# A change to a kernel

A Trainium2 kernel in raw Bass for eight cores. Each change is traced through the code before it is run; then its result is given, and at the end why.

## The inputs

From the reference program:

~~~python
kernel_name = 'mk_sandwich_d1_jaxref_4096_1839da'
def setup_inputs(seed: int = 0):
    np.random.seed(seed)
    _w = jnp.asarray
    def _L0_attn_setup():
        import math
        import jax, jax.numpy as jnp
        import numpy as np
        NUM_HEADS = 32
        HIDDEN = 4096
        HEAD_DIM = HIDDEN // NUM_HEADS
        NEG_INF = -1e+30
        def _alibi_slopes(n: int) -> jnp.ndarray:
            cp2 = 2 ** math.floor(math.log2(n))
            base = 2.0 ** (-2.0 ** (-(math.log2(cp2) - 3)))
            slopes = base ** np.arange(1, cp2 + 1, dtype=np.float64)
            if cp2 != n:
                extra_base = 2.0 ** (-2.0 ** (-(math.log2(2 * cp2) - 3)))
                rem = min(cp2, n - cp2)
                extra = extra_base ** np.arange(1, 1 + 2 * rem, 2, dtype=np.float64)
                slopes = np.concatenate([slopes, extra])
            return jnp.asarray(slopes, dtype=jnp.float32)
        key = jax.random.key(seed)
        k1, k2, k3 = jax.random.split(key, 3)
        B, S = (2, 2048)
        hidden_states = jax.random.normal(k1, (B, S, HIDDEN), dtype=jnp.float32)
        Wqkv = jax.random.normal(k2, (HIDDEN, NUM_HEADS * HEAD_DIM + 2 * HEAD_DIM), dtype=jnp.float32) * 0.02
        Wo = jax.random.normal(k3, (HIDDEN, HIDDEN), dtype=jnp.float32) * 0.02
        return {'hidden_states': hidden_states, 'Wqkv': Wqkv, 'Wo': Wo}
    _L0_attn_in = _L0_attn_setup()
    def _L0_ffn_setup():
        import jax, jax.numpy as jnp
        import numpy as np
        import math
        D = 4096
        TOKENS = (4, 2048)
        P = 0.8
        def conn_dense(kernel, x):
            w = jnp.where(kernel, jnp.asarray(1.0, x.dtype), jnp.asarray(-1.0, x.dtype))
            return x @ w
        def ei_dense(x, kernel, scale, p):
            in_dim = x.shape[-1]
            ne = round(in_dim * p)
            x_exc = x[..., :ne]
            x_inh = x[..., ne:]
            xx = jnp.concatenate([x_exc, -p / (1.0 - p) * x_inh], axis=-1)
            return scale * conn_dense(kernel, xx)
        key = jax.random.key(seed)
        ks = jax.random.split(key, 4)
        x = jax.random.normal(ks[0], (*TOKENS, D), dtype=jnp.float32)
        k0 = jax.random.bernoulli(ks[1], 0.5, (D, D))
        k1 = jax.random.bernoulli(ks[2], 0.5, (D, D))
        k2 = jax.random.bernoulli(ks[3], 0.5, (D, D))
        s = jnp.asarray(1.0 / math.sqrt(D), dtype=jnp.float32)
        return {'x': x, 'k0': k0, 's0': s, 'k1': k1, 's1': s, 'k2': k2, 's2': s}
    _L0_ffn_in = _L0_ffn_setup()
    _d = {
        "L0_attn_hidden_states": _L0_attn_in["hidden_states"],
        "L0_attn_Wqkv": _L0_attn_in["Wqkv"],
        "L0_attn_Wo": _L0_attn_in["Wo"],
        "L0_ffn_k0": _L0_ffn_in["k0"],
        "L0_ffn_s0": _L0_ffn_in["s0"],
        "L0_ffn_k1": _L0_ffn_in["k1"],
        "L0_ffn_s1": _L0_ffn_in["s1"],
        "L0_ffn_k2": _L0_ffn_in["k2"],
        "L0_ffn_s2": _L0_ffn_in["s2"],
    }
    _x0 = _d["L0_attn_hidden_states"]
    _d["L0_attn_hidden_states"] = jax.random.normal(jax.random.fold_in(jax.random.key(seed), 1), (8, 2048, 4096), dtype=_x0.dtype)
    del _x0
    return _d
~~~

## The kernel

This version passes the check below. Parts that the changes do not touch are left out, as marked.

~~~python
import math
import contextlib
import numpy as np
import ml_dtypes
import concourse.bass as bass
import concourse.mybir as mybir
from concourse.bass_utils import run_bass_kernel_spmd
F32 = mybir.dt.float32
BF16 = mybir.dt.bfloat16
U8 = mybir.dt.uint8
AF = mybir.ActivationFunctionType
ALU = mybir.AluOpType
D = 4096
S = 2048
NH = 32
HD = 128
NE = 3277
TB = 512
NB = 4
EPS = 1e-5
SCALE = float(np.float32(HD ** -0.5))
NEG = -1e30
# ... lines 23 to 29 stand in the diff
    return [float(np.float32(base ** (h + 1))) for h in range(NH)]
SLOPES = _slopes()
def _tier(h):
    if h < 4:
        return 64
    if h < 8:
        return 128
    if h < 12:
        return 256
    return 512
def _subtiles(h, qq, kt):
    qs = max(0, kt * 128 - qq * 512)
    T = _tier(h)
    qg0 = qq * 512 + qs
    qg_end = (qq + 1) * 512
    subs = []
    q = qg0
    while q < qg_end:
        q_hi = min(qg_end, (q // T + 1) * T)
        subs.append((q - qg0, q_hi - q, kt * 128 - (q_hi - 1)))
        q = q_hi
    return qs, 512 - qs, subs
def _plan_ebias():
    cols = {}
    for h in range(NH):
        for qq in range(4):
            for kt in range(4 * qq + 4):
                for _, _, delta in _subtiles(h, qq, kt)[2]:
                    cols.setdefault((h, delta), len(cols))
    tab = np.zeros((128, max(1, len(cols))), dtype=np.float32)
    p = np.arange(128, dtype=np.float64)
    for (h, delta), c in cols.items():
        tab[:, c] = (SLOPES[h] * (p + delta)).astype(np.float32)
    return cols, tab
EB_COLS, EB_TAB = _plan_ebias()
ORDER = [("qkv", 0), ("wo", 0),
         ("qkv", 1), ("f1", 0), ("f2", 0), ("f3", 0), ("wo", 1),
         ("qkv", 2), ("f1", 1), ("f2", 1), ("f3", 1), ("wo", 2),
         ("qkv", 3), ("f1", 2), ("f2", 2), ("wo", 3), ("f3", 2),
         ("f1", 3), ("f2", 3), ("f3", 3)]
LN_AT = {("wo", 0): [(0, 1)], ("qkv", 1): [(1, 0)], ("wo", 1): [(0, 2)],
         ("qkv", 2): [(1, 1)], ("wo", 2): [(0, 3)], ("qkv", 3): [(1, 2)],
         ("f3", 2): [(1, 3)]}
LN2_AT = {("wo", 1): 0, ("wo", 2): 1, ("f1", 3): 2}
ATT_AT = {("f1", 0): 1, ("f1", 1): 2, ("f1", 2): 3}
QKV_ORDER = [32, 33] + list(range(32))
NTILES = {"qkv": 34, "wo": 32, "f1": 32, "f2": 32, "f3": 32}
BASE, AFFB, EVAB, EVDB = {}, {}, {}, {}
_n = _a = _ea = _ed = 0
for _st in ORDER:
    BASE[_st], AFFB[_st], EVAB[_st], EVDB[_st] = _n, _a, _ea, _ed
    _n += NTILES[_st[0]]
    _a += 32 if _st[0] in ("f1", "f2", "f3") else 0
    _ea += NTILES[_st[0]] if _st[0] in ("qkv", "wo", "f3") else 0
    _ed += 32 if _st[0] in ("f1", "f2") else 0
NT_ALL = _n
LNI = {(0, 0): 0}
for _st in ORDER:
    for _l in LN_AT.get(_st, []):
        LNI[_l] = len(LNI)
XUSE = [(0, 0, tl) for tl in range(4)]
for _st in ORDER:
    if _st in LN2_AT:
        XUSE += [(2, LN2_AT[_st], tl) for tl in range(4)]
    for _k, _i in LN_AT.get(_st, []):
        XUSE += [(_k, _i, tl) for tl in range(4)]
XUSE += [(2, 3, tl) for tl in range(4)]
XI = {use: n for n, use in enumerate(XUSE)}
N1 = {use: n for n, use in enumerate([x for x in XUSE if x[0] == 1])}
N2 = {use: n for n, use in enumerate([x for x in XUSE if x[0] == 2])}
RQ = {}
for _tl in range(4):
    RQ["x", 0, 0, _tl] = len(RQ)
for _st in ORDER:
    if _st[0] == "qkv" and _st[1] > 0:
        RQ["y", _st[1] - 1] = len(RQ)
    if _st == ("f3", 2):
        RQ["y", 3] = len(RQ)
    if _st in LN2_AT:
        RQ["f", LN2_AT[_st]] = len(RQ)
    for _k, _i in LN_AT.get(_st, []):
        for _tl in range(4):
            RQ["x", _k, _i, _tl] = len(RQ)
RQ["f", 3] = len(RQ)
# ... lines 114 to 129 stand in the diff
    ATT_BASE[_i] = _j
    _j += len(att_steps(_i))
def diag_count(i):
    return sum(NH * 4 for _ in range(i))
def t_slots(stage):
    if stage in LN2_AT:
        return [15 + 5 * tl for tl in range(4)], [13 + 5 * tl for tl in range(4)]
    return [6 + 6 * tl for tl in range(4)], [4 + 6 * tl for tl in range(4)]
def build_program():
    nc = bass.Bass("TRN2", target_bir_lowering=False)
    x_h = nc.dram_tensor("x", [S, D], F32, kind="ExternalInput").ap()
    wq_h = nc.dram_tensor("wq", [34, 128, D], F32, kind="ExternalInput").ap()
    wo_h = nc.dram_tensor("wo", [32, 128, D], F32, kind="ExternalInput").ap()
    k_h = [nc.dram_tensor(f"k{n}", [32, 128, D], U8, kind="ExternalInput").ap()
# ... lines 144 to 150 stand in the diff
    eb_h = nc.dram_tensor("ebias", [128, EB_TAB.shape[1]], F32,
                          kind="ExternalInput").ap()
    x1_h = nc.dram_tensor("x1sp", [S, D], F32, kind="Internal").ap()
    out_h = nc.dram_tensor("out", [S, D], F32, kind="ExternalOutput").ap()
    ctx = contextlib.ExitStack()
    def sbt(name, shape, dt):
        return ctx.enter_context(nc.sbuf_tensor(name, shape, dt))
    Xb = sbt("Xb", [128, 32 * TB], BF16)
    Qb = sbt("Qb", [128, 32 * TB], BF16)
# ... lines 160 to 174 stand in the diff
    sv1 = sbt("sv1", [1, 4], F32)
    svec = sbt("svec", [128, 12], F32)
    cst = sbt("cst", [128, 2], F32)
    bnx = sbt("bnx", [128, 8, 6], F32)
    mvx = sbt("mvx", [128, 2, 2], F32)
    lnx = sbt("lnx", [128, 4], F32)
    rsx = sbt("rsx", [128, 2], F32)
    bny = sbt("bny", [128, 4, 8, 6], F32)
    mvy = sbt("mvy", [128, 4, 2], F32)
    rsy = sbt("rsy", [128, 4], F32)
    c1 = sbt("c1", [128, 4, 4], F32)
    bnf = sbt("bnf", [128, 4, 8, 6], F32)
    mvf = sbt("mvf", [128, 4, 2], F32)
    rsf = sbt("rsf", [128, 4], F32)
    cc = sbt("cc", [128, 4], F32)
    cm = sbt("cm", [128, 4], F32)
# ... lines 191 to 197 stand in the diff
    sIni = sem("sIni")
    sW = [sem(f"sW{n}") for n in range(NS)]
    sAff = sem("sAff")
    sTile = sem("sTile")
    sEvA = sem("sEvA")
    sEvD = sem("sEvD")
    sST = sem("sST")
# ... lines 205 to 210 stand in the diff
    sZN = sem("sZN")
    sTr = sem("sTr")
    sTev = sem("sTev")
    sXL = [sem("sXL0"), sem("sXL1")]
    sX1 = sem("sX1")
    sX1S = [sem("sX1S0"), sem("sX1S1")]
    sO2 = sem("sO2")
    sOUT = [sem("sOUT0"), sem("sOUT1")]
    def fm(buf, c):
        return buf[:, c * TB:(c + 1) * TB]
    def tm(buf, tl, lo, hi):
        return buf[:, tl * D + lo:tl * D + hi]
    def t_dst(buf, r, tl):
        return buf[:, :].rearrange("p (c n) -> p c n", n=TB)[
            :, r * 8:r * 8 + 8, tl * 128:(tl + 1) * 128]
    LN_DST = {0: Xb, 1: Vx}
    def ln_dst(kind, i):
        return Qb if (kind, i) == (1, 3) else LN_DST[kind]
    class Once:
        def __init__(self, e):
            self.e = e
            self.seen = {}
        def wait_ge(self, s, v):
            if v > self.seen.get(id(s), 0):
                self.seen[id(s)] = v
                self.e.wait_ge(s, v)
    with ctx:
# ... lines 238 to 256 stand in the diff
                v.tensor_scalar(svec[:, 4:6], svec[:, 0:2], 2.0, None, ALU.mult)
                v.tensor_scalar(svec[:, 6:7], svec[:, 2:3], 1.0, None, ALU.mult)
                v.tensor_scalar(svec[:, 7:9], svec[:, 0:2], 2.0 * EI, None, ALU.mult)
        with nc.Block() as blk:
            @blk.gpsimd
            def _(gp):
                for stage in ORDER:
                    kind, i = stage
                    for p in range(NTILES[kind]):
                        n = BASE[stage] + p
                        if kind == "qkv":
                            src = wq_h[QKV_ORDER[p]]
                        elif kind == "wo":
                            src = wo_h[p]
                        else:
                            src = k_h[("f1", "f2", "f3").index(kind)][p]
                        if n >= NS:
                            gp.wait_ge(sTile, n - NS + 1)
                        gp.dma_start(out=wst[:, n % NS, :], in_=src
# ... lines 276 to 279 left out
            def _(sy):
                for u, use in enumerate(XUSE):
                    kind, i, tl = use
                    row = i * TB + tl * 128
                    src = x1_h if kind == 2 else x_h
                    for hf in range(2):
# ... lines 286 to 293 left out
                        sy.dma_start(out=xf[:, hf * 2048:(hf + 1) * 2048],
                                     in_=src[row:row + 128,
# ... lines 296 to 308 left out
                                         in_=xf[:, hf * 2048:(hf + 1) * 2048]
                                         ).then_inc(sOUT[hf], 16)
            @blk.tensor
            def _(t):
                tw = Once(t)
                free = {}
                def bank(b):
                    if b in free:
                        tw.wait_ge(*free[b])
                    return pb[b]
                def weight(stage, p):
                    n = BASE[stage] + p
                    if stage[0] in ("f1", "f2", "f3"):
                        tw.wait_ge(sAff, AFFB[stage] + p + 1)
# ... lines 323 to 349 stand in the diff
                    h, kt = steps[j]
                    qs, wd, _ = _subtiles(h, i, kt)
                    g = ATT_BASE[i] + j
                    tw.wait_ge(sEvA, EVAB["qkv", i] + 2 + h + 1)
                    bank(S0 + g % 2)
                    t.matmul(pb[S0 + g % 2][:, 0:wd],
                             KT[:, kt * 128:(kt + 1) * 128],
                             Qb[:, h * TB + qs:(h + 1) * TB],
                             start=True, stop=True).then_inc(sST, 1)
                    free[S0 + g % 2] = (sEXP, g + 1)
                def transposes(kind, i, tl):
                    L = 4 * LNI[kind, i] + tl
                    tw.wait_ge(sZN, L + 1)
                    for r in range(4):
                        b = T0 + r % 2
                        bank(b)
                        for c in range(8):
                            m = t.transpose(pt[b][:, c, :],
                                            zn[:, (r * 8 + c) * 128:
                                               (r * 8 + c + 1) * 128], idt[:])
                        m.then_inc(sTr, 1)
                        free[b] = (sTev, 4 * L + r + 1)
                def beside(stage, p):
                    for kind, i in LN_AT.get(stage, []):
                        for tl, slot in enumerate(t_slots(stage)[0]):
                            if slot == p:
                                transposes(kind, i, tl)
                def feature_major(stage, src, due, ai, off, fo):
                    kind, i = stage
                    for p in range(NTILES[kind]):
                        w = weight(stage, p)
                        b = (BASE[stage] + p) % 2
                        bank(b)
                        if fo == 33 and p == 1:
                            for tl in range(4):
                                for c in range(32):
                                    m = t.matmul(
                                        pb[b][:, tl * 128:(tl + 1) * 128],
                                        src[:, c * TB + tl * 128:
                                            c * TB + tl * 128 + 128],
                                        w[:, c * 128:(c + 1) * 128],
                                        start=(c == 0), stop=(c == 31))
                        else:
                            for c in range(32):
                                if kind == "f2" and p == 0 and c >= 29:
                                    tw.wait_ge(sEvD, EVDB["f1", i] + c + 1)
                                m = t.matmul(pb[b][:, :],
                                             w[:, c * 128:(c + 1) * 128],
# ... lines 398 to 407 stand in the diff
                        else:
                            free[b] = (sEvD, EVDB[stage] + p + 1)
                        beside(stage, p)
                def token_major(stage, src):
                    kind, i = stage
                    for s in range(8):
                        for g in range(4):
                            p = 4 * s + g
# ... lines 416 to 422 stand in the diff
                                b = (4 * s + tl) % 6
                                if g == 0:
                                    bank(b)
                                for ii in range(8):
                                    c = g * 8 + ii
                                    m = t.matmul(
                                        pb[b][:, :],
                                        src[:, c * TB + tl * 128:
                                            c * TB + tl * 128 + 128],
                                        w[:, ii * 512:(ii + 1) * 512],
                                        start=(c == 0), stop=(c == 31))
# ... lines 434 to 461 stand in the diff
                        token_major(stage, Vx)
            @blk.vector
            def _(v):
                vw = Once(v)
                done = {"aff": 0}
                def affine_to(kidx):
                    while done["aff"] < kidx:
                        a = done["aff"]
                        st = [x for x in ORDER if x[0] in ("f1", "f2", "f3")
                              and AFFB[x] <= a < AFFB[x] + 32][0]
                        n = BASE[st] + a - AFFB[st]
                        vw.wait_ge(sW[n % NS], 16 * (n // NS + 1))
                        v.tensor_scalar(wst[:, n % NS, :], wst[:, n % NS, :],
                                        2.0, -1.0, ALU.mult, ALU.add
# ... lines 476 to 486 left out
                def normalise(use):
                    kind, i, tl = use
                    L = 4 * LNI[kind, i] + tl
                    vw.wait_ge(sRs, RQ["x", kind, i, tl] + 1)
                    if L > 0:
                        vw.wait_ge(sTr, 4 * L)
                    v.tensor_scalar(zn[:, :], xf[:, :], mvx[:, L % 2, 0:1],
                                    rsx[:, L % 2:L % 2 + 1],
                                    ALU.subtract, ALU.mult).then_inc(sZN, 1)
                def ln0(i):
                    for tl in range(4):
                        use = (0, i, tl)
                        vw.wait_ge(sXL[0], 16 * (XI[use] + 1))
                        vw.wait_ge(sXL[1], 16 * (XI[use] + 1))
# ... lines 501 to 504 left out
                def ln1(i):
                    vw.wait_ge(sRs, RQ["y", i] + 1)
                    v.scalar_tensor_tensor(c1[:, i, :], mvy[:, :, 0], -1.0,
                                           rsy[:, :], ALU.mult, ALU.mult)
                    for tl in range(4):
                        use = (1, i, tl)
                        for hf in range(2):
                            vw.wait_ge(sXL[hf], 16 * (XI[use] + 1))
                            lo, hi = hf * 2048, (hf + 1) * 2048
                            v.scalar_tensor_tensor(
                                xf[:, lo:hi], tm(Ub, tl, lo, hi),
                                rsy[:, tl:tl + 1], xf[:, lo:hi],
                                ALU.mult, ALU.add).then_inc(sX1, 1)
# ... lines 518 to 523 left out
                def ln2(i):
                    vw.wait_ge(sRs, RQ["f", i] + 1)
                    v.scalar_tensor_tensor(cm[:, :], mvf[:, :, 0], -1.0,
                                           rsf[:, :], ALU.mult, ALU.mult)
# ... lines 528 to 530 left out
                    for tl in range(4):
                        for hf in range(2):
                            vw.wait_ge(sXL[hf], 16 * (XI[2, i, tl] + 1))
                            lo, hi = hf * 2048, (hf + 1) * 2048
                            v.scalar_tensor_tensor(
                                xf[:, lo:hi], tm(Xb, tl, lo, hi),
                                rsf[:, tl:tl + 1], xf[:, lo:hi],
                                ALU.mult, ALU.add)
                            v.drain()
                            v.tensor_scalar(xf[:, lo:hi], xf[:, lo:hi],
                                            cc[:, tl:tl + 1], None, ALU.add
                                            ).then_inc(sO2, 1)
                            yield
                def att_mask(i, j):
                    steps = att_steps(i)
                    if j < len(steps):
                        h, kt = steps[j]
                        g = ATT_BASE[i] + j
                        if kt >= 4 * i:
                            vw.wait_ge(sST, g + 1)
                            v.tensor_tensor(pb[S0 + g % 2][:, 0:128],
                                            pb[S0 + g % 2][:, 0:128],
# ... lines 553 to 566 stand in the diff
                    ps = pb[(BASE[stage] + p) % 2]
                    if p < 26:
                        m = v.tensor_scalar(fm(dst, p), ps[:, :],
                                            svec[:, 4 + layer:5 + layer], 0.0,
                                            ALU.mult, ALU.max)
                        if p == 25:
                            v.drain()
                            m = v.tensor_scalar(fm(dst, p), fm(dst, p), cs[:, 0:1],
                                                None, ALU.mult)
                    else:
                        m = v.tensor_scalar(fm(dst, p), ps[:, :],
                                            svec[:, 7 + layer:8 + layer], 0.0,
                                            ALU.mult, ALU.min)
                    m.then_inc(sEvD, 1)
                def slice_stats(stage, s, src, st):
                    for tl in range(4):
                        vw.wait_ge(sEvA, EVAB[stage] + 4 * s + tl + 1)
                        v.bn_stats(st[:, tl, s, :], tm(src, tl, s * 512, (s + 1) * 512))
                def whole_stats(st, mv):
                    v.drain()
                    for tl in range(4):
                        m = v.bn_aggr(mv[:, tl, :],
                                      st[:, tl, :, :].rearrange("p a b -> p (a b)"))
# ... lines 590 to 609 stand in the diff
                        dst = Ub if kind == "f1" else Vx
                        affine_to(AFFB[stage] + 2)
# ... lines 612 to 627 stand in the diff
                        if stage in LN2_AT:
                            sides.append(ln2(LN2_AT[stage]))
                        for k, li in LN_AT.get(stage, []):
                            sides.append(ln0(li) if k == 0 else ln1(li))
                        if kind == "f3":
                            affine_to(AFFB[stage] + 2)
                        for s in range(8):
                            for g in range(4):
                                if kind == "f3":
                                    affine_to(min(AFFB[stage] + 4 * s + g + 3,
                                                  AFFB[stage] + 32))
                                if g == 1 and s > 0:
                                    slice_stats(stage, s - 1, src, st)
                                p = 4 * s + g
# ... lines 642 to 644 left out
                                for side in sides:
                                    if next(side, 1) is None:
                                        break
                        for side in sides:
                            for _ in side:
                                pass
                        slice_stats(stage, 7, src, st)
                        whole_stats(st, mv)
                for _ in ln2(3):
                    pass
            @blk.scalar
            def _(s):
                sw = Once(s)
                def rstd(key, var, dst):
# ... lines 659 to 662 left out
                    s.activation(dst, lnx[:, 0:n], AF.Exp, scale=cst[:, 1:2]
# ... lines 664 to 668 left out
                def t_evac(kind, i, tl):
                    L = 4 * LNI[kind, i] + tl
                    for r in range(4):
                        sw.wait_ge(sTr, 4 * L + r + 1)
                        s.activation(t_dst(ln_dst(kind, i), r, tl),
                                     pt[T0 + r % 2][:, :, :], AF.Identity
                                     ).then_inc(sTev, 1)
                def beside(stage, p):
                    for kind, i in LN_AT.get(stage, []):
# ... lines 678 to 682 left out
                                rstd_row(kind, i, tl)
                def exps(i, j):
                    h, kt = att_steps(i)[j]
                    qs, wd, subs = _subtiles(h, i, kt)
                    g = ATT_BASE[i] + j
                    sw.wait_ge(sST, g + 1)
                    if kt >= 4 * i:
                        sw.wait_ge(sMSK, diag_count(i) + 4 * h + kt - 4 * i + 1)
                    sw.wait_ge(sPV, g - 3)
                    for off, w, delta in subs:
                        col = EB_COLS[h, delta]
                        m = s.activation(PT[:, g % 4, off:off + w],
                                         pb[S0 + g % 2][:, off:off + w],
                                         AF.Exp, bias=eb[:, col:col + 1], scale=SCALE)
                    m.then_inc(sEXP, 1)
# ... lines 698 to 711 stand in the diff
                            if p == 0:
                                m = s.activation(KT[:, i * TB:(i + 1) * TB],
# ... lines 714 to 720 stand in the diff
                                m = s.activation(fm(Qb, p - 2), ps[:, :], AF.Identity)
                            m.then_inc(sEvA, 1)
                            if p == 0 and i > 0:
                                rstd(("y", i - 1), mvy[:, :, 1], rsy[:, :])
                            beside(stage, p)
                        if i == 0:
                            for j in range(120, 128):
                                exps(0, j)
# ... lines 729 to 742 stand in the diff
                            for g in range(4):
                                p = 4 * sl + g
                                if g == 3:
                                    sw.wait_ge(sTile, BASE[stage] + p + 1)
                                    for tl in range(4):
                                        b = (4 * sl + tl) % 6
                                        if kind == "wo":
                                            m = s.activation(
                                                tm(dst, tl, sl * 512, sl * 512 + 512),
                                                pb[b][:, :], AF.Identity)
                                        else:
                                            m = s.activation(
                                                tm(dst, tl, sl * 512, sl * 512 + 512),
                                                pb[b][:, :], AF.Identity,
                                                scale=svec[:, 6:7])
                                        m.then_inc(sEvA, 1)
                                if p == 0 and stage in LN2_AT:
                                    rstd(("f", LN2_AT[stage]), mvf[:, :, 1], rsf[:, :])
                                if p == 0 and stage == ("f3", 2):
                                    rstd(("y", 3), mvy[:, :, 1], rsy[:, :])
                                beside(stage, p)
                rstd(("f", 3), mvf[:, :, 1], rsf[:, :])
# ... lines 765 to 778 stand in the diff
        w.reshape(32, 128, nf, 128).transpose(2, 1, 0, 3)).reshape(nf, 128, D)
def _by_slices(w):
    return np.ascontiguousarray(
        w.reshape(4, 8, 128, 8, 512).transpose(3, 0, 2, 1, 4)).reshape(32, 128, D)
def kernel(L0_attn_hidden_states, L0_attn_Wqkv, L0_attn_Wo,
           L0_ffn_k0, L0_ffn_s0, L0_ffn_k1, L0_ffn_s1, L0_ffn_k2, L0_ffn_s2):
    x = np.ascontiguousarray(np.asarray(L0_attn_hidden_states, dtype=np.float32))
    wq = _by_features(np.asarray(L0_attn_Wqkv, dtype=np.float32))
    wo = _by_slices(np.asarray(L0_attn_Wo, dtype=np.float32))
    k0 = _by_features(np.asarray(L0_ffn_k0).view(np.uint8))
    k1 = _by_features(np.asarray(L0_ffn_k1).view(np.uint8))
    k2 = _by_slices(np.asarray(L0_ffn_k2).view(np.uint8))
    sv = np.zeros((1, 4), dtype=np.float32)
# ... lines 792 to 801 stand in the diff
    out = np.stack([r["out"] for r in res.results], axis=0)
    return out.astype(np.float32)
~~~

## The check

Each version is built for the chip and then run in the instruction-level simulator with its race detector on. The run must end, and the outputs must be finite and agree with the reference within bounds. A version can fail by a data race, a semaphore race, a deadlock, NaN or inf, wrong values, a read of memory that it has not written, or a refusal by the build. The simulator fills memory that was never written with NaN and refuses most reads of bytes that still belong to an earlier tile.

## Change 1, to the kernel above

~~~diff
--- before.py
+++ after.py
@@ -23,7 +23,8 @@
 EI = -4.0
 NS = 4
 S0, S1 = 2, 3
-PV0, DN0 = 4, 6
+PV0 = 4
+VW = 132
 T0 = 6
 def _slopes():
     base = 2.0 ** (-2.0 ** (-(math.log2(32) - 3)))
@@ -114,16 +115,29 @@
 def att_steps(i):
     return [(h, kt) for h in range(NH) for kt in range(4 * i + 4)]
 def att_due(i):
-    out = {}
+    steps, turn, move = {}, {}, {}
     n = len(att_steps(i))
-    if i == 0:
-        for j in range(n):
-            out.setdefault((4 + j // 4, 2 * (j % 4) + 1), []).append(j)
-        return out
-    for j in range(n):
-        m = j * 506 // n
-        out.setdefault((m // 8, m % 8), []).append(j)
-    return out
+    for j in range(n + 2):
+        if i == 0:
+            at = 8 * (4 + j // 4) + 2 * (j % 4) + 1
+        else:
+            at = j * 500 // (n + 2)
+        steps.setdefault((at // 8, at % 8), []).append(j)
+        h = head_end(i, j - 2)
+        if h is not None:
+            m = at + 2
+            while m % 8 not in (3, 5):
+                m += 1
+            turn.setdefault((m // 8, m % 8), []).append(h)
+            move.setdefault((m // 8, m % 8 + 2), []).append(h)
+    return steps, turn, move
+def head_end(i, j):
+    steps = att_steps(i)
+    if 0 <= j < len(steps) and steps[j][1] == 4 * i + 3:
+        return steps[j][0]
+    return None
+LATE0 = {123: (29, 0), 127: (30, 1), 130: (31, T0)}
+NO_ATT = ({}, {}, {})
 ATT_BASE = {}
 _j = 0
 for _i in range(4):
@@ -144,7 +158,6 @@
            for n in range(3)]
     sv_h = nc.dram_tensor("svals", [1, 4], F32, kind="ExternalInput").ap()
     id_h = nc.dram_tensor("ident", [128, 128], BF16, kind="ExternalInput").ap()
-    on_h = nc.dram_tensor("ones128", [128, 128], BF16, kind="ExternalInput").ap()
     onr_h = nc.dram_tensor("onesrow", [1, 128], F32, kind="ExternalInput").ap()
     tri_h = nc.dram_tensor("tri", [128, 128], F32, kind="ExternalInput").ap()
     cs_h = nc.dram_tensor("cs", [128, 1], F32, kind="ExternalInput").ap()
@@ -160,15 +173,15 @@
     Ub = sbt("Ub", [128, 32 * TB], BF16)
     Vx = sbt("Vx", [128, 32 * TB], BF16)
     KT = sbt("KT", [128, S], BF16)
-    Vb = sbt("Vb", [128, 16, 128], BF16)
+    Vb = sbt("Vb", [128, 16, VW], BF16)
     wst = sbt("wst", [128, NS, D], BF16)
     xf = sbt("xf", [128, D], F32)
     zn = sbt("zn", [128, D], BF16)
     PT = sbt("PT", [128, 4, TB], BF16)
-    DR = sbt("DR", [128, TB], F32)
+    At = sbt("At", [128, 2, 4, 128], BF16)
+    rc = sbt("rc", [128, 4], F32)
     eb = sbt("eb_sb", [128, EB_TAB.shape[1]], F32)
     idt = sbt("idt", [128, 128], BF16)
-    on1 = sbt("on1", [128, 128], BF16)
     onr = sbt("onr", [1, 128], F32)
     tri = sbt("tri_sb", [128, 128], F32)
     cs = sbt("cs_sb", [128, 1], F32)
@@ -191,7 +204,7 @@
     pb = [ctx.enter_context(nc.psum_tensor(f"pb{n}", [128, 512], F32))
           for n in range(8)]
     pt = {n: pb[n].ap().bitcast(BF16).rearrange("p (c n) -> p c n", n=128)
-          for n in (T0, T0 + 1)}
+          for n in (0, 1, T0, T0 + 1)}
     def sem(name):
         return ctx.enter_context(nc.semaphore(name))
     sCon = sem("sCon")
@@ -205,6 +218,8 @@
     sMSK = sem("sMSK")
     sEXP = sem("sEXP")
     sPV = sem("sPV")
+    sNM = sem("sNM")
+    sAT = sem("sAT")
     sATe = sem("sATe")
     sMv = sem("sMv")
     sRs = sem("sRs")
@@ -238,19 +253,20 @@
         with nc.Block() as blk:
             @blk.sync
             def _(sy):
-                for dst, src in ((idt[:], id_h), (on1[:], on_h), (onr[:], onr_h),
+                for dst, src in ((idt[:], id_h), (onr[:], onr_h),
                                  (tri[:], tri_h), (cs[:], cs_h), (eb[:], eb_h),
                                  (sv1[:], sv_h)):
                     sy.dma_start(out=dst, in_=src).then_inc(sCon, 16)
             @blk.tensor
             def _(t):
-                t.wait_ge(sCon, 7 * 16)
+                t.wait_ge(sCon, 6 * 16)
                 t.matmul(pb[0][:, 0:4], onr[:, :], sv1[0:1, 0:4],
                          start=True, stop=True).then_inc(sIni, 1)
             @blk.vector
             def _(v):
                 v.memset(cst[:, 0:1], EPS)
                 v.memset(cst[:, 1:2], -0.5)
+                v.memset(Vb[:, :, 128:129], 1.0)
                 v.wait_ge(sIni, 1)
                 v.tensor_scalar(svec[:, 0:4], pb[0][:, 0:4], 1.0, None, ALU.mult)
                 v.drain()
@@ -323,27 +339,33 @@
                     else:
                         tw.wait_ge(sW[n % NS], 16 * (n // NS + 1))
                     return wst[:, n % NS, :]
-                def pv_den(i, j):
+                def pv(i, j):
                     h, kt = att_steps(i)[j]
                     qs, wd, _ = _subtiles(h, i, kt)
                     g = ATT_BASE[i] + j
                     hh = i * NH + h
-                    last = kt == 4 * i + 3
-                    if kt == 0:
-                        bank(DN0 + hh % 2)
-                        bank(PV0 + hh % 2)
                     tw.wait_ge(sEXP, g + 1)
-                    t.matmul(pb[DN0 + hh % 2][:, qs:512], on1[:, :],
-                             PT[:, g % 4, 0:wd], start=(kt == 0), stop=last)
-                    t.matmul(pb[PV0 + hh % 2][:, qs:512], Vb[:, kt, :],
-                             PT[:, g % 4, 0:wd], start=(kt == 0), stop=last
-                             ).then_inc(sPV, 1)
-                    if last:
-                        free[DN0 + hh % 2] = (sATe, 2 * hh + 1)
-                        free[PV0 + hh % 2] = (sATe, 2 * hh + 2)
+                    for q in range(qs // 128, 4):
+                        if kt == 0:
+                            bank(PV0 + q)
+                        m = t.matmul(pb[PV0 + q][:, 0:129],
+                                     PT[:, g % 4, q * 128 - qs:q * 128 - qs + 128],
+                                     Vb[:, kt, 0:129],
+                                     start=(kt == 0), stop=(kt == 4 * i + q))
+                        if kt == 4 * i + q:
+                            free[PV0 + q] = (sNM, 4 * hh + q + 1)
+                    m.then_inc(sPV, 1)
+                def att_transpose(i, h, b):
+                    hh = i * NH + h
+                    tw.wait_ge(sNM, 4 * hh + 4)
+                    bank(b)
+                    for q in range(4):
+                        m = t.transpose(pt[b][:, q, :], At[:, hh % 2, q, :], idt[:])
+                    m.then_inc(sAT, 1)
+                    free[b] = (sATe, hh + 1)
                 def att(i, j):
                     if j >= 2:
-                        pv_den(i, j - 2)
+                        pv(i, j - 2)
                     steps = att_steps(i)
                     if j >= len(steps):
                         return
@@ -398,10 +420,12 @@
                                              fm(src, c),
                                              start=(c == 0), stop=(c == 31))
                                 if c % 4 == 3 and c < 31:
-                                    for j in due.get((off + p, c // 4), []):
+                                    for j in due[0].get((off + p, c // 4), []):
                                         att(ai, j)
+                                    for h in due[1].get((off + p, c // 4), []):
+                                        att_transpose(ai, h, 1 - b)
                         m.then_inc(sTile, 1)
-                        for j in due.get((off + p, 7), []):
+                        for j in due[0].get((off + p, 7), []):
                             att(ai, j)
                         if kind == "qkv":
                             free[b] = (sEvA, EVAB[stage] + p + 1)
@@ -416,7 +440,7 @@
                             w = weight(stage, p)
                             if s == 0:
                                 if kind == "wo":
-                                    tw.wait_ge(sATe, 2 * (i * NH + 8 * (g + 1)))
+                                    tw.wait_ge(sATe, i * NH + 8 * (g + 1))
                                 else:
                                     tw.wait_ge(sEvD, EVDB["f2", i] + 8 * (g + 1))
                             for tl in range(4):
@@ -434,28 +458,29 @@
                                 if g == 3:
                                     free[b] = (sEvA, EVAB[stage] + 4 * s + tl + 1)
                             m.then_inc(sTile, 1)
+                            if stage == ("wo", 0) and p == 0:
+                                att_transpose(0, *LATE0[130])
                             beside(stage, p)
                 for tl in range(4):
                     transposes(0, 0, tl)
-                due, ai = {}, None
+                due, ai = NO_ATT, None
                 for stage in ORDER:
                     kind, i = stage
                     if kind == "qkv":
                         tw.wait_ge(sTev, 16 * (LNI[0, i] + 1))
-                        feature_major(stage, Xb, att_due(0) if i == 0 else {}, 0, 0, 33)
+                        feature_major(stage, Xb, att_due(0) if i == 0 else NO_ATT, 0, 0, 33)
                         if i == 0:
                             for j in range(120, 130):
                                 att(0, j)
+                                if j in LATE0:
+                                    att_transpose(0, *LATE0[j])
                     elif kind == "f1":
                         tw.wait_ge(sTev, 16 * (LNI[1, i] + 1))
                         ai = ATT_AT.get(stage)
-                        due = att_due(ai) if ai else {}
+                        due = att_due(ai) if ai else NO_ATT
                         feature_major(stage, ln_dst(1, i), due, ai, 0, 0)
                     elif kind == "f2":
                         feature_major(stage, Ub, due, ai, 32, 0)
-                        if ai:
-                            for j in range(2):
-                                att(ai, len(att_steps(ai)) + j)
                     elif kind == "wo":
                         token_major(stage, Qb)
                     else:
@@ -553,14 +578,22 @@
                                             tri[:], ALU.add).then_inc(sMSK, 1)
                     if j >= 2:
                         h, kt = steps[j - 2]
-                        if kt == 4 * i + 3:
-                            hh = i * NH + h
+                        q = kt - 4 * i
+                        hh = i * NH + h
+                        if q == 0 and hh >= 2:
+                            vw.wait_ge(sAT, hh - 1)
+                        if q >= 0:
                             vw.wait_ge(sPV, ATT_BASE[i] + j - 1)
-                            v.reciprocal(DR[:, :], pb[DN0 + hh % 2][:, :]
-                                         ).then_inc(sATe, 1)
+                            v.reciprocal(rc[:, q:q + 1], pb[PV0 + q][:, 128:129])
                             v.drain()
-                            v.tensor_tensor(fm(Qb, h), pb[PV0 + hh % 2][:, :],
-                                            DR[:, :], ALU.mult).then_inc(sATe, 1)
+                            v.tensor_scalar(At[:, hh % 2, q, :], pb[PV0 + q][:, 0:128],
+                                            rc[:, q:q + 1], None, ALU.mult
+                                            ).then_inc(sNM, 1)
+                def att_move(i, h, b):
+                    vw.wait_ge(sAT, i * NH + h + 1)
+                    v.tensor_scalar(fm(Qb, h).rearrange("p (q n) -> p q n", n=128),
+                                    pt[b][:, 0:4, :], 1.0, None, ALU.mult
+                                    ).then_inc(sATe, 1)
                 def hidden(stage, dst, p):
                     vw.wait_ge(sTile, BASE[stage] + p + 1)
                     layer = ("f1", "f2").index(stage[0])
@@ -590,20 +623,30 @@
                     m.then_inc(sMv, 1)
                 for _ in ln0(0):
                     pass
-                due, ai = {}, None
+                due, ai = NO_ATT, None
                 for stage in ORDER:
                     kind, i = stage
                     if kind == "qkv":
                         if i == 0:
-                            for j in range(130):
-                                att_mask(0, j)
+                            due = att_due(0)
+                            for p in range(34):
+                                for e in range(8):
+                                    for j in due[0].get((p, e), []):
+                                        att_mask(0, j)
+                                    for h in due[2].get((p, e), []):
+                                        att_move(0, h, 1 - (BASE[stage] + p) % 2)
+                            for j in range(120, 131):
+                                if j < 130:
+                                    att_mask(0, j)
+                                if j in LATE0:
+                                    att_move(0, *LATE0[j])
                         else:
                             for _ in ln1(i - 1):
                                 pass
                     elif kind in ("f1", "f2"):
                         if kind == "f1":
                             ai = ATT_AT.get(stage)
-                            due = att_due(ai) if ai else {}
+                            due = att_due(ai) if ai else NO_ATT
                         side = ln2(LN2_AT[stage]) if stage in LN2_AT else iter(())
                         off = 0 if kind == "f1" else 32
                         ahead = 32 if stage == ("f2", 2) else 34
@@ -612,16 +655,15 @@
                         for p in range(32):
                             affine_to(AFFB[stage] + min(p + 3, ahead))
                             for e in range(8):
-                                for j in due.get((off + p, e), []):
+                                for j in due[0].get((off + p, e), []):
                                     att_mask(ai, j)
+                                for h in due[2].get((off + p, e), []):
+                                    att_move(ai, h, 1 - (BASE[stage] + p) % 2)
                             hidden(stage, dst, p)
                             if p >= 2 and p % 3 == 0:
                                 next(side, None)
                         for _ in side:
                             pass
-                        if kind == "f2" and ai:
-                            for j in range(2):
-                                att_mask(ai, len(att_steps(ai)) + j)
                     else:
                         src, st, mv = (Ub, bny, mvy) if kind == "wo" else (Xb, bnf, mvf)
                         sides = []
@@ -698,14 +740,14 @@
                 for tl in range(4):
                     rstd_row(0, 0, tl)
                     t_evac(0, 0, tl)
-                due, ai = {}, None
+                due, ai = NO_ATT, None
                 for stage in ORDER:
                     kind, i = stage
                     if kind == "qkv":
-                        due = att_due(0) if i == 0 else {}
+                        due = att_due(0) if i == 0 else NO_ATT
                         for p in range(34):
                             for e in range(8):
-                                for j in due.get((p, e), []):
+                                for j in due[0].get((p, e), []):
                                     exps(0, j)
                             sw.wait_ge(sTile, BASE[stage] + p + 1)
                             ps = pb[(BASE[stage] + p) % 2]
@@ -714,7 +756,7 @@
                                                  ps[:, :], AF.Identity)
                             elif p == 1:
                                 m = s.activation(
-                                    Vb[:, 4 * i:4 * i + 4, :],
+                                    Vb[:, 4 * i:4 * i + 4, 0:128],
                                     ps[:, :].rearrange("p (a b) -> p a b", b=128),
                                     AF.Identity)
                             else:
@@ -729,14 +771,15 @@
                     elif kind in ("f1", "f2"):
                         if kind == "f1":
                             ai = ATT_AT.get(stage)
-                            due = att_due(ai) if ai else {}
+                            due = att_due(ai) if ai else NO_ATT
                         if stage in LN2_AT:
                             rstd(("f", LN2_AT[stage]), mvf[:, :, 1], rsf[:, :])
                         off = 0 if kind == "f1" else 32
                         for p in range(32):
                             for e in range(8):
-                                for j in due.get((off + p, e), []):
-                                    exps(ai, j)
+                                for j in due[0].get((off + p, e), []):
+                                    if j < len(att_steps(ai)):
+                                        exps(ai, j)
                     else:
                         dst = Ub if kind == "wo" else Xb
                         for sl in range(8):
@@ -765,14 +808,13 @@
     return nc
 def _consts():
     ident = np.eye(128, dtype=ml_dtypes.bfloat16)
-    ones128 = np.ones((128, 128), dtype=ml_dtypes.bfloat16)
     onesrow = np.ones((1, 128), dtype=np.float32)
     pp = np.arange(128)
     tri = np.where(pp[:, None] > pp[None, :], np.float32(NEG),
                    np.float32(0.0)).astype(np.float32)
     cs = np.where(25 * 128 + pp[:, None] < NE, np.float32(1.0),
                   np.float32(EI)).astype(np.float32)
-    return ident, ones128, onesrow, tri, cs
+    return ident, onesrow, tri, cs
 def _by_features(w):
     nf = w.shape[1] // 128
     return np.ascontiguousarray(
@@ -792,10 +834,10 @@
     sv[0, 0] = np.float32(L0_ffn_s0)
     sv[0, 1] = np.float32(L0_ffn_s1)
     sv[0, 2] = np.float32(L0_ffn_s2)
-    ident, ones128, onesrow, tri, cs = _consts()
+    ident, onesrow, tri, cs = _consts()
     nc = build_program()
     base = dict(wq=wq, wo=wo, k0=k0, k1=k1, k2=k2, svals=sv,
-                ident=ident, ones128=ones128, onesrow=onesrow, tri=tri,
+                ident=ident, onesrow=onesrow, tri=tri,
                 cs=cs, ebias=EB_TAB)
     in_maps = [dict(base, x=np.ascontiguousarray(x[c])) for c in range(8)]
     res = run_bass_kernel_spmd(nc, in_maps, core_ids=list(range(8)))
~~~

### Trace

1. Hunks, in order.
 - Constants: DN0 is gone, PV0 = 4 now spans banks 4 to 7, and VW = 132.
 - `att_due` returns (steps, turn, move); `head_end`, LATE0 and NO_ATT are new.
 - `on_h`/`on1`/`DR` are removed. `At` [128,2,4,128] BF16 and `rc` [128,4] are added, and `Vb` rows are 132 wide.
 - `pt` gains banks 0 and 1. sNM and sAT are new. sCon target is 6*16, and a memset of Vb column 128 is added.
 - PE: `pv` and `att_transpose` replace `pv_den`, and the waits of wo on sATe are halved.
 - DVE: `att_mask` normalises per q into At, and `att_move` copies to Qb. The i = 0 schedule is interleaved.
 - ACT: the schedule tuples are used, `exps` is guarded, and V is evacuated to 0:128.
 - Host: `ones128` is gone.

2. Constants load. The DMA list is idt, onr, tri, cs, eb, sv1, which is six, and `t.wait_ge(sCon, 6 * 16)` matches. The host drops `ones128` together with `on_h`, and `_consts` is unpacked as five values. SBUF changes by -2048-256+2048+16+128 = -112 bytes. No space question arises.

3. Ones column. `v.memset(Vb[:, :, 128:129], 1.0)` runs in the first Block and PE reads it in the second. ACT writes only `Vb[:, 4*i:4*i+4, 0:128]`, so the column survives. `Vb[:, kt, 0:129]` for kt up to 4i+3 has rows written by qkv 0..i.

4. PV shapes. The score tile is [keys, queries], so `PT[:, g % 4, q*128-qs : +128]` as stationary gives out[query, d], and column 128 is the sum over keys. i=0, kt=0: qs=0, q=0..3, columns 0, 128, 256, 384. kt=2: qs=256, q=2,3, columns 0 and 128. kt=3: q=3 only. i=1, kt=1: qs = max(0, 128-512) = 0, all four q. Start comes at kt=0 for each q, stop at kt=4i+q, and later kt skip that q. Each q has its own bank, so could a `start` wipe another group's bits? The clear is limited to its 2 KiB bank, as the Trainium skill's PSUM page states; closed. Output is 129 fp32, within one bank.

5. Release of PV banks. `free[PV0 + q] = (sNM, 4*hh+q+1)`. DVE increments sNM once per q in order, so head 0 gives 1..4 and head 1 gives 5..8. The increment sits on the `tensor_scalar`, the last reader of the bank. DVE waits `sPV >= ATT_BASE + j - 1`, which is the count after pv(j-2). While pv(kt=4i+1) writes banks 5 to 7, DVE reads bank 4. No shared bank.

6. Does PE wait on DVE in a circle? In att(j) with pv(j-2) at kt=0, PE needs the previous head's q=3, normalised in att_mask(j-1). That needs sST of j-1 and pv(j-3), both issued earlier. PE then issues S of j, which att_mask(j) needs. No circle.

7. At reuse. At q==0, hh>=2, DVE waits `sAT >= hh - 1`, so head hh-2 has been transposed. i=0: head h ends at j-2 = 4h+3, so j=4h+5, at=8(5+h)+3, turn slot (5+h,5), move (5+h,7). Head h+2's q=0 runs at j=4h+10, at=8(6+h)+5. That is later than (5+h,5), so PE gets there first. For i>=1 a head spans about 15.6 slots, and rounding adds at most 5 to at+2; the q=0 step of head h+2 lies more than one head later.

8. Slots. Turns fall only at 3 or 5, and PE visits c//4 = 0..6 inside the c loop. Moves fall at 5 or 7 in the same p, which DVE visits with e in 0..7. The last step for i>=1 is j=n+1: at = (n+1)*500//(n+2) = 499, m=501, slot (62,5), move (62,7). This is f2 p=30, so the removed tail loops of two steps are covered by range(n+2). Two turns in one tile would need a gap under 8; the least is about 10.

9. Borrowed bank 1-b. Tile p writes b. `bank(1 - b)` first waits for the evacuation of tile p-1 (sEvA in qkv 0, sEvD in f1/f2), then free becomes (sATe, hh+1), and tile p+1 waits for that. On DVE, hidden(p-1) precedes tile p's slots and att_move precedes hidden(p), so no cycle appears. For f2 p=0, 1-b holds f1's tile 31; hidden(f1,31) waits only for sTile, already given. In qkv 0, ACT evacuates p-1 after that tile's exps, whose masks DVE issues by (p-1,7); the move there needs only PE slot 5 of p-1.

10. End of i=0. Steps up to j=119 lie in p<=33, and heads up to 28 turn at p=33. Late: j=123 turns head 29 in bank 0. Its end is step 119, normalised in att_mask(121), so sNM reaches 120, as awaited. Bank 0's entry is (sATe,29), met by DVE's move at (33,7). j=127 turns head 30 in bank 1 (tile 33's sEvA). In att_mask(126), hh=31 waits sAT >= 30, given at 123. PE's range stops at 129; head 31 is turned after wo 0 p=0.

11. Does wo 0 p=0 depend on head 31? It waits `sATe >= 8`, banks 0 and 1 need sATe 30 and 31, and 2 and 3 need sEXP. All are met before DVE blocks at j=130. Then `bank(T0)` waits sNM 127, below the 128 already awaited. Only g=3 needs sATe 32, after the transpose. LN transposes start at slot 6 and bank 6 then waits sATe 32. Token-major banks stop at 5.

12. Qb overwrite. att_move for head h waits sAT hh+1, which PE raises after every score matmul of head h. The Trainium skill's TensorE page gives matmuls completing in program order, so no reader of Qb remains. sATe now counts one per head, and wo waits `i*NH + 8*(g+1)`, which matches features c = 8g..8g+7.

13. Operands. The transpose writes bf16 PSUM from bf16 At; move reads bf16 PSUM and writes SBUF with unit shape [128,4,128] on both sides. `rc` is written, drained, then read as pointer scalar. DVE reads one PSUM tensor at a time. All 512 columns moved were written by four transposes. Reciprocal reads column 128, written at every kt.

14. ACT. `exps` is guarded by `j < len` in f1/f2; in qkv 0 due steps stay below 120, then 120..127. PT reuse with `sPV >= g-3` still means pv(g-4) finished, since the increment is on the last q's matmul. Sides LN2 and LN transposes run in stages without attention; banks 6 and 7 carry sTev or sNM entries across, awaited by `bank`.

15. Weighing. Values are algebraically those of before, with one bf16 rounding of the normalised output as before. The riskiest access is the transpose into the borrowed bank 1-b; `bank(b)` before it and `free[b] = (sATe, hh + 1)` after it close both sides. The next riskiest is the head 31 hand-over into wo 0, traced free of a cycle. A few unprinted lines remain, but no printed line points to a fault, so the forecast is that the check is passed.

Verdict before the run: it passes the check (chance of passing: 88 in 100).

### Result

The version passed the check. It also gave the right result on a Trainium2 chip.

## Why change 1 passed

A near version deadlocked:

~~~text
DeadlockException: Deadlock detected!
simulate(): machine quiescent with 5 timeline(s) still parked — deadlock:
  Core 0: DVE waits for PE, PE waits for ACT, ACT waits for DVE.
  Core 0: DVE is stuck at I-34211 (EventSemaphore, just before kernel.py:586): sAT (Sem115) is 29 and must be >= 30. PE I-4013 (Matmult, kernel.py:363) would add 1, but comes 40 instructions after I-3973, where PE is stuck; 98 more instructions would add to it.
[cut]
~~~

From that version to this one:

~~~diff
--- before.py
+++ after.py
@@ -137,5 +137,5 @@
         return steps[j][0]
     return None
-LATE0 = [h for (slot, _), hs in att_due(0)[1].items() if slot > 33 for h in hs]
+LATE0 = {123: (29, 0), 127: (30, 1), 130: (31, T0)}
 NO_ATT = ({}, {}, {})
 ATT_BASE = {}
@@ -460,6 +460,5 @@
                             m.then_inc(sTile, 1)
                             if stage == ("wo", 0) and p == 0:
-                                for n, h in enumerate(LATE0):
-                                    att_transpose(0, h, T0 + n % 2)
+                                att_transpose(0, *LATE0[130])
                             beside(stage, p)
                 for tl in range(4):
@@ -474,4 +473,6 @@
                             for j in range(120, 130):
                                 att(0, j)
+                                if j in LATE0:
+                                    att_transpose(0, *LATE0[j])
                     elif kind == "f1":
                         tw.wait_ge(sTev, 16 * (LNI[1, i] + 1))
@@ -635,8 +636,9 @@
                                     for h in due[2].get((p, e), []):
                                         att_move(0, h, 1 - (BASE[stage] + p) % 2)
-                            for j in range(120, 130):
-                                att_mask(0, j)
-                            for n, h in enumerate(LATE0):
-                                att_move(0, h, T0 + n % 2)
+                            for j in range(120, 131):
+                                if j < 130:
+                                    att_mask(0, j)
+                                if j in LATE0:
+                                    att_move(0, *LATE0[j])
                         else:
                             for _ in ln1(i - 1):
~~~

The place most easily broken is the end of attention 0. For head 31 at `q == 0`, in `att_mask(0, 126)`, DVE executes `vw.wait_ge(sAT, hh - 1)`, so `sAT` must be 30: head 29 must already be transposed. Regular turns reach only head 28, at slot (33,5).

The near version left heads 29 to 31 for `wo` 0, p=0, behind all of PE's `att(0, j)` calls. Its message fits: DVE stuck with `sAT` 29, needing 30, while the PE instruction that would add 1 comes 40 instructions after the stuck one. The other two legs are likely these: `pv(0, 127)` waits for `sEXP` 128, and `exps(0, 127)` waits for `sMSK` 128, which `att_mask(0, 127)` would give after DVE's blocked step.

`LATE0 = {123: (29, 0), 127: (30, 1), 130: (31, T0)}`, with `att_transpose(0, *LATE0[j])` inside PE's loop, raises `sAT` to 30 right after `att(0, 123)`. DVE's matching moves release banks 0 and 1. Only head 31 stays for `wo` 0, and no later head of this attention waits on it. The rule comes from the code: an in-order queue must not place the increment behind work that needs the waiter.

The trace in hindsight. The forecast was right. Step 10 decided it: "hh=31 waits sAT >= 30, given at 123" is the edge whose absence stopped the near version. Step 11 closed the remaining hand-over of head 31.

Step 8 is false in "at = (n+1)*500//(n+2) = 499": that holds for i=3 only; for i=1 and i=2 it is 498. After rounding, m is 501 in all three, so slot (62,5) stands. Its least gap of about 10 between turns holds for i>=1 only; for i=0 the turns are exactly 8 apart, which still gives one per tile. Step 2 is false in "unpacked as five values": after the change `_consts` returns four values and `ident, onesrow, tri, cs = _consts()` unpacks four, so the two sides still match.

The result settles in the simulator the doubts about circular waits in steps 6, 9 and 11 and about bank sharing in step 5. The chip run gave the right result too.

To carry over. When transposes or other consumers are deferred past the end of a pipelined loop, find the last buffer-reuse wait inside that loop and check that its increment is issued on the other engine's queue before anything that depends on the waiter.
